# A change to a kernel

A Trainium2 kernel in raw Bass. Each change is traced through the code before it is run; then its result is given, and at the end why.

## The inputs

From the reference program:

~~~python
kernel_name = 'mk_decoder_preln_d2_seqx_r8_1fea44'
~~~

The reference program's inputs, by name, type and shape:

~~~text
x: float32 [4, 256, 256]
ctx_1024: float32 [4, 256, 128]
L0_attn_Wq: float32 [256, 256]
L0_attn_Wk: float32 [64, 256]
L0_attn_Wv: float32 [64, 256]
L0_attn_Wo: float32 [256, 256]
L0_xattn_in_proj_w: float32 [256, 128]
L0_xattn_conv_w: float32 [256, 1, 4]
L0_xattn_conv_b: float32 [256]
L0_xattn_x_proj_w: float32 [40, 256]
L0_xattn_dt_proj_w: float32 [256, 8]
L0_xattn_dt_proj_b: float32 [256]
L0_xattn_A_log: float32 [256, 16]
L0_xattn_D: float32 [256]
L0_ffn_gate_w: float32 [704, 256]
L0_ffn_up_w: float32 [704, 256]
L0_ffn_down_w: float32 [256, 704]
L0_ffn_gate_s: float32 [704]
L0_ffn_up_s: float32 [704]
L0_ffn_down_s: float32 [256]
L1_attn_w_qkv: float32 [3072, 256]
L1_attn_w_o: float32 [256, 2048]
L1_attn_qn_g: float32 [128]
L1_attn_qn_b: float32 [128]
L1_attn_kn_g: float32 [128]
L1_attn_kn_b: float32 [128]
L1_xattn_in_proj_w: float32 [256, 128]
L1_xattn_conv_w: float32 [256, 4]
L1_xattn_conv_b: float32 [256]
L1_xattn_x_proj_w: float32 [40, 256]
L1_xattn_dt_proj_w: float32 [256, 8]
L1_xattn_dt_proj_b: float32 [256]
L1_xattn_A_log: float32 [256, 16]
L1_xattn_D: float32 [256]
L1_ffn_Wr: float32 [32, 256]
L1_ffn_br: float32 [32]
L1_ffn_W1: float32 [32, 128, 256]
L1_ffn_W2: float32 [32, 256, 128]
L1_ffn_Ws1: float32 [256, 256]
L1_ffn_Ws2: float32 [256, 256]
~~~

## The kernel

This version passes the check below. Parts that the changes do not touch are left out, as marked.

~~~python
from contextlib import ExitStack
import concourse.bass as bass
import numpy as np
from concourse import mybir
F32 = mybir.dt.float32
BF16 = mybir.dt.bfloat16
F32R = mybir.dt.float32r
I32 = mybir.dt.int32
ALU = mybir.AluOpType
ACT = mybir.ActivationFunctionType
AX = mybir.AxisListType
P = 128
B, S, HID = 4, 256, 256
T = B * S
NT = T // P
HC = HID // P
DM, DI, DS, DC, DR = 128, 256, 16, 4, 8
# ... lines 18 to 40 left out
PK_DB = PK_CB + DT
# ... lines 42 to 55 left out
class Chain:
    def __init__(self, eng, sem):
        self.eng, self.sem, self.n = eng, sem, 0
    def step(self, ins):
        self.n += 1
        ins.then_inc(self.sem, 1)
        return self.n
    def wait(self, mark=None):
        self.eng.wait_ge(self.sem, self.n if mark is None else mark)
    def link(self, ins):
        self.step(ins)
        self.wait()
def build(nc, io, out):
    ctx = ExitStack()
    with ctx:
        def sb(name, shape, dt=F32):
            return ctx.enter_context(nc.sbuf_tensor(name, shape, dt))
        def sem(name):
            return ctx.enter_context(nc.semaphore(name))
        X = sb("X", [P, NT, HID])
        hidden_base = nc.sbuf_base
        H = sb("H", [P, NT, HID])
        hT = sb("hT", [P, HC, T])
        ctx_base = -(-nc.sbuf_base // 32) * 32
        ctxp = sb("ctxp", [P, B, S + DC - 1])
        pk_base = -(-nc.sbuf_base // 32) * 32
        pkb = sb("pkb", [P, PK_N])
        pk = [pkb, pkb]
        skip = sb("skip", [P, 2, DT])
        dtw = [sb(f"dtw{l}", [DR, DI]) for l in range(2)]
        LW = [pk[l][:, PK_CW:PK_CW + DC * DI].rearrange("p (k n) -> p k n", k=DC) for l in range(2)]
        scan_base = nc.sbuf_base
        DEL = sb("DEL", [P, DT, T])
        DU = sb("DU", [P, DT, T])
        ACC = sb("ACC", [P, DT, T])
        U = ACC
        dA = [sb(f"dA{s}", [P, DT, T]) for s in range(2)]
        hS = [sb(f"hS{s}", [P, DT, T]) for s in range(2)]
        BCb = [sb(f"BCb{s}", [P, 2, HALF]) for s in range(SB_LOADS)]
        def ring(tiles, g):
            k = g % RING
            flat = tiles[k // 2][:].rearrange("p d t -> p (d t)")
            return flat[:, DT * HALF * (k % 2):DT * HALF * (k % 2) + DT * HALF].rearrange("p (d t) -> p d t", d=DT)
        def qring(tiles, q):
            k = q % (HRING if tiles is hS else DRING)
            flat = tiles[k // 4][:].rearrange("p d t -> p (d t)")
            return flat[:, DT * S * (k % 4):DT * S * (k % 4) + DT * S].rearrange("p (d t) -> p d t", d=DT)
        def qbc(q):
            k = q % BRING
            flat = BCb[k // 2][:].rearrange("p r t -> p (r t)")
            return flat[:, 2 * S * (k % 2):2 * S * (k % 2) + 2 * S].rearrange("p (r t) -> p r t", r=2)
        batch = lambda b: slice(S * b, S * b + S)
        pair = lambda pr: slice(HALF * pr, HALF * pr + HALF)
        prep = lambda k: (k // 2, k % 2)
        def split(name, place, shape):
            return nc.alloc_sbuf_tensor_at(name, shape, F32R, offset=scan_base + place * DT * T * 4)
        def part(name, shape, offset):
            return nc.alloc_sbuf_tensor_at(name, shape, F32R, offset=offset)
        w1_homes = [pk_base, scan_base + 4 * DT * T * 6 + 4096, scan_base + 4 * DT * T * 4,
                    scan_base + 4 * DT * T * 4 + 4096, scan_base + 4 * DT * T * 7 + 4096 * 3, ctx_base]
        W1h = [part(f"W1h{n}", [P, HC, 512], w1_homes[n]) for n in range(6)]
        H1h = [part(f"H1h{hf}", [P, HC, HALF], hidden_base + 4096 * hf) for hf in range(2)]
        H1l = part("H1l", [P, HC, T], hidden_base + 4 * NT * HID)
        hTh, hTl = split("hTh", 0, [P, HC, T]), split("hTl", 1, [P, HC, T])
        MHh, MHl = split("MHh", 2, [P, 2, T]), split("MHl", 3, [P, 2, T])
        Wh, Wl = split("Wh", 4, [P, WRING, 512]), split("Wl", 5, [P, WRING, 512])
        negA = sb("negA", [P, DT * DS])
        cbh = sb("cbh", [P, DT])
        ident = sb("ident", [P, P])
        identb = sb("identb", [P, P], BF16)
        mask0 = sb("mask0", [P, W0 + P], BF16)
        mask1 = sb("mask1", [P, 3 * P], BF16)
        tabs = sb("tabs", [P, 6, 2, D1])
        lnst = sb("lnst", [P, NT, 6])
# ... lines 130 to 135 stand in the diff
        WO1 = WA[:, 0:H1 * HID].rearrange("p (h n) -> p h n", h=H1)
        fsc = sb("fsc", [P, 3, NI])
        dsc = sb("dsc", [P, HID])
        wb_base = nc.sbuf_base
        WB = sb("WB", [P, HC, NQ1 + 2 * NK1])
        WQKV0 = WB[:, 0, 0:HC * NQKV0].rearrange("p (c n) -> p c n", c=HC)
        WO0 = WB[:, 0, HC * NQKV0:HC * NQKV0 + HC * HID].rearrange("p (c n) -> p c n", c=HC)
        WE = [WB[:, 0, 512 * s:512 * s + 512] for s in range(WRING)]
        WS = [WB[:, 1, 512 * s:512 * s + 512] for s in range(2)]
        WRT = WB[:, 1, 1024:1024 + HC * E].rearrange("p (c e) -> p c e", c=HC)
        BR = WB[0:E, 1, 1024 + HC * E:1024 + HC * E + 1]
        W1l = part("W1l", [P, HC, NQ1 + 2 * NK1], wb_base)
        wmean = sb("wmean", [P, HC, H1 + KV1])
        arena = sb("arena", [P, 48 * 256])
        kb = 256
        def ar(k0, n):
            return arena[:, int(k0 * kb):int(k0 * kb) + n]
        Q0 = ar(0, NT * NQKV0).rearrange("p (t n) -> p t n", t=NT)
        RA = ar(12, NT * NQK0).rearrange("p (t n) -> p t n", t=NT)
        RB = ar(22, NT * NQK0).rearrange("p (t n) -> p t n", t=NT)
        SQ0 = ar(12, NT * NQKV0)
        K40 = ar(12, NT * KV0 * P).rearrange("p (t g n) -> p t g n", t=NT, g=KV0)
        cos0 = ar(32, 2 * NQK0).rearrange("p (h n) -> p h n", h=2)
        sin0 = ar(35, 2 * NQK0).rearrange("p (h n) -> p h n", h=2)
        qT0 = ar(32, KV0 * T).rearrange("p (g t) -> p g t", g=KV0)
        kT0 = ar(40, KV0 * T).rearrange("p (g t) -> p g t", g=KV0)
        TH0 = [ar(12 + 2.5 * i, 2 * (W0 + P)).rearrange("p (r n) -> p r n", r=2) for i in range(2)]
        PT0 = [WB[:, 1, 4 * S * i:4 * S * i + 4 * S].rearrange("p (r k q) -> p r k q", r=2, k=2) for i in range(2)]
        st0 = ar(30, 4 * NT * NQKV0 // D0).rearrange("p (i n) -> p i n", i=4)
        V0 = ar(20, NT * (2 * D0 + 1)).rearrange("p (t n) -> p t n", t=NT)
        rden0 = sb("rden0", [P, 4])
        O0 = tabs.rearrange("p a b c -> p (a b c)")[:, 0:S]
        aT0 = hT
        QK0, QKV0 = Q0[:, :, 0:NQK0], Q0.rearrange("p t (n d) -> p (t n) d", d=D0)
        nh0 = NT * NQKV0 // D0
        heads0 = lambda a: a.unsqueeze(2).broadcast_to([P, nh0, D0])
        tb0 = lambda a: a.rearrange("p (b h) n -> p b h n", h=2)
        def temps(k):
            if k == 1:
                two = lambda a: a.rearrange("p (d t) -> p d t", d=DT)
                return (two(ar(38, 1024)), two(ar(42, 1024)), two(WB[:, 0, 2048:3072]), ar(46, 512)[0:DR + 2 * DS, :])
            i = k % 2
# ... lines 178 to 193 left out
        jst = sb("jst", [P, 2, 3, 8])
        nm1 = sb("nm1", [P, 2, 2])
        sum1 = sb("sum1", [P, 2, 2])
        rc1 = sb("rc1", [P, 2, 2])
# ... lines 198 to 232 left out
        names = """act_chain dve_chain pool_chain init lw_ready conv_mm conv_tanh u_half u_ready xdbl_mm xdbl_copied bc_stored0 bc_stored1
            dtpre_mm sp_abs sp_max sp_exp sp_one sp_ln delta_ready du_ready skip_ready da_cols_zero da_ready dbu_ready scan_done c_ready acc_mm y_out
            ln_mv ln_rstd ln_h ln_tr_mm ln_tr_act ln_tr_dve qkv0_mm qkv0_copied rope0_cos rope0_sin rope0_add rope0_mean rope0_rot rope0_sq rope0_rs rope0_done v0_ready k4_ready tr0_mm tr0_copied
            s0_mm s0_tanh s0_exp pv0_mm pv0_copied pv0_tr at0_den at0_ready a_tr_mm a_tr_act a_tr_dve o0_mm x_new fsc_ready gate_tanh gate_h gate_mm gate_t nega_exp nega_ready pt0_fill
# ... lines 237 to 247 left out
        TR_LNS = [0, 2, 3, 5]
# ... lines 249 to 255 left out
        def _(sp):
            sp.dma_start(ctxp[:], io["ctxp"]).then_inc(ld["ctx"], 16)
            sp.dma_start(pk[0][:], io["pk0"]).then_inc(ld["pk0"], 16)
            sp.dma_start(X[:], xr).then_inc(ld["x"], 16)
# ... lines 260 to 296 left out
            sp.wait_ge(s["o0_mm"], 2)
            sp.dma_start(WDN, io["wdn"]).then_inc(ld["wdn"], 16)
            sp.dma_start(rope1, io["rope1"]).then_inc(ld["rope1"], 16)
            sp.dma_start(gains, io["gains"]).then_inc(ld["rope1"], 16)
            sp.dma_start(WB[:], io["wqkv1"]).then_inc(ld["wqkv1"], 16)
            for q in range(QSTEPS):
                load_bq(q)
            sp.wait_ge(s["job_mm"], len(JOB))
            sp.wait_ge(s["v_mm"], B)
            for i in range(2):
                sp.dma_start(WS[i], io["we"][E + i]).then_inc(ld["shared"], 16)
            sp.dma_start(WRT, io["wrt"]).then_inc(ld["route"], 16)
            sp.dma_start(BR, io["br"]).then_inc(ld["route"], 16)
            for e in range(WRING):
                sp.dma_start(WE[e], io["we"][e]).then_inc(ld_we[e], 16)
            sp.wait_ge(s["gate_stored"], 16)
            for e in range(WRING):
                sp.dma_start(GB[e], gate_dram[e].partition_broadcast(P)).then_inc(ld_gb[e], 16)
            with sp.Fori(1, E // WRING, 1) as i:
                for k in range(WRING):
                    sp.wait_ge(s["m_lo"], WRING * i + (k - WRING + 3))
                    sp.dma_start(WE[k], io["we"][bass.ds(WRING * i + k, 1)].rearrange("a p n -> (a p) n")).then_inc(ld_we[k], 16)
                    sp.dma_start(GB[k], gate_dram[bass.ds(WRING * i + k, 1)].rearrange("a t -> (a t)").partition_broadcast(P)).then_inc(ld_gb[k], 16)
            for hf in range(2):
                sp.wait_ge(s["x_new"], XN_GATE1 + 1 + hf)
                sp.dma_start(outr[:, 4 * hf:4 * hf + 4, :], X[:, 4 * hf:4 * hf + 4, :]).then_inc(s["out_done"], 16)
            sp.wait_ge(s["out_done"], 32)
        W1_V, W1_K = 5, 4
        W1_ORDER = [W1_V, W1_K, 0, 1, 2, 3]
        @block.gpsimd
        def _(pool):
            gp = nc.gpsimd
            ch = Chain(pool, s["pool_chain"])
            gp.memset(mhalf[:], -0.5).then_inc(s["init"], 1)
            floor = float(np.exp(np.float32(-SOFTCAP)))
            for i in range(2):
                gp.memset(PT0[i][:, :, 0, W0:S], floor).then_inc(s["pt0_fill"], 1)
                gp.memset(PT0[i][:, :, 1, 0:P], floor).then_inc(s["pt0_fill"], 1)
            pool.wait_ge(s["init"], 1)
            def ln_rstd(L, halves=(0, 1)):
                for hf in halves:
# ... lines 338 to 344 stand in the diff
                    pool.wait_ge(s["dbu_ready"], LAYER_STEPS + q + 2)
                pool.wait_ge(ld_bq[q % BRING], bq_count(q))
                h = qring(hS, q)
                gp.tensor_tensor(h, h, qbc(q)[:, 1:2, :].broadcast_to([P, DT, S]), ALU.mult).then_inc(s["c_ready"], 1)
            def zero_cols(l, slot):
                k = 3 if l else 0
                if slot == 0:
                    for pr in range(2 if l else 1):
                        pool.wait_ge(s[f"bc_stored{pr}"], 16 * (l + 1))
                    pool.wait_ge(s["dtpre_mm"], k + 1)
                else:
                    pool.wait_ge(s["delta_ready"], k + 1)
                gp.memset(dA[slot][:].rearrange("p d (b s) -> p (d b) s", b=B)[:, :, 0:1], 0.0).then_inc(s["da_cols_zero"], 1)
            ln_rstd(0)
            zero_cols(0, 0)
            zero_cols(0, 1)
            def times_c(g):
                pool.wait_ge(s["scan_done"], g + 1)
                pool.wait_ge(s["dbu_ready"], g + 2)
                pool.wait_ge(ld_bc[g % SB_LOADS], 16 * (g // SB_LOADS + 1))
                h = ring(hS, g)
                gp.tensor_tensor(h, h, BCb[g % SB_LOADS][:, 1:2, :].broadcast_to([P, DT, HALF]), ALU.mult).then_inc(s["c_ready"], 1)
            for g in POOL_STEPS:
                if g == 6:
                    pool.wait_ge(s["rope0_done"], 1)
                    gp.memset(V0[:, :, D0:D0 + 1], 1.0).then_inc(s["pt0_fill"], 1)
                times_c(g)
            ln_rstd(1)
            ln_rstd(2)
            pool.wait_ge(ld["wdn"], 16)
            pool.wait_ge(ld["ffn"], 48)
            for i in range(NI):
                m = mlen(i)
                gp.tensor_tensor(WDN[0:m, i, :], WDN[0:m, i, :], dsc[0:m, :], ALU.mult).then_inc(s["wdn_ready"], 1)
            pool.wait_ge(s["w1_mean"], 1)
            for c in range(HC):
                w = WB[:, c, 0:NQ1 + NK1].rearrange("p (h d) -> p h d", d=D1)
                gp.tensor_tensor(w, w, wmean[:, c, :].unsqueeze(2).broadcast_to([P, H1 + KV1, D1]), ALU.add).then_inc(s["w1_centered"], 1)
            def w1_low(k):
                n = W1_ORDER[k]
                pool.wait_ge(s["w1_hi"], k + 1)
                w = WB[:, :, 512 * n:512 * n + 512]
                gp.tensor_tensor(W1l[:, :, 512 * n:512 * n + 512], w, W1h[n][:].bitcast(F32), ALU.subtract).then_inc(s["w1_lo"], 1)
# ... lines 388 to 397 left out
            ln_rstd(3, (0,))
# ... lines 399 to 402 left out
            ln_rstd(3, (1,))
            w1_low(5)
            def job(j):
                pool.wait_ge(s["job_sum"], j + 1)
                st = jst[:, j % 2]
                ch.link(gp.tensor_scalar(st[:, 1, :], st[:, 0, :], 1.0 / D1, 1e-5, ALU.mult, ALU.add))
                gp.tensor_tensor(st[:, 2, :], st[:, 1, :], mhalf[:], ALU.pow).then_inc(s["job_rstd"], 1)
# ... lines 410 to 415 left out
            ln_rstd(4)
            def w_low(x, src):
                slot = x % WRING
                gp.tensor_tensor(Wl[:, slot, :], src, Wh[:, slot, :].bitcast(F32), ALU.subtract).then_inc(s["w_lo"], 1)
            def hid_low(p):
                gp.tensor_tensor(MHl[:, p, :], MH[p], MHh[:, p, :].bitcast(F32), ALU.subtract).then_inc(s["m_lo"], 1)
# ... lines 422 to 424 left out
            ln_rstd(5)
            pool.wait_ge(s["h_hi"], 2)
            z = slice(512, 1024)
            gp.tensor_tensor(hTl[:, :, z], hT[:, :, z], hTh[:, :, z].bitcast(F32), ALU.subtract).then_inc(s["h_lo_pool"], 1)
# ... lines 429 to 447 left out
        def _(act):
            sc = nc.scalar
            ch = Chain(act, s["act_chain"])
            def conv_tanh(k, d):
# ... lines 452 to 456 left out
                sc.activation(DEL[:, d, pair(pr)], ps[:, CONV_BANK[l] + 2 * pr + d, :], ACT.Tanh,
                              bias=cbh[:, d:d + 1], scale=0.5).then_inc(s["conv_tanh"], 1)
            def u_half(k, d):
# ... lines 460 to 462 left out
                sc.activation(DU[:, d, pair(pr)], ps[:, CONV_BANK[l] + 2 * pr + d, :], ACT.Identity,
                              bias=cbh[:, d:d + 1], scale=0.5).then_inc(s["u_half"], 1)
# ... lines 465 to 475 left out
            def softplus(k):
# ... lines 477 to 479 left out
                for d in range(DT):
                    sc.activation(e[:, d, :], ps[:, CONV_BANK[l] + 2 * pr + d, :], ACT.Abs,
                                  bias=pk[l][:, PK_DB + d:PK_DB + d + 1]).then_inc(s["sp_abs"], 1)
                act.wait_ge(s["sp_abs"], DT * (k + 1))
                sc.activation(e, e, ACT.Exp, scale=-1.0).then_inc(s["sp_exp"], 1)
                if k == 0:
                    return
                for d in range(DT):
                    sc.activation(DEL[:, d, pair(pr)], ps[:, CONV_BANK[l] + 2 * pr + d, :], ACT.Relu,
                                  bias=pk[l][:, PK_DB + d:PK_DB + d + 1]).then_inc(s["sp_max"], 1)
                act.wait_ge(s["sp_exp"], k + 1)
                sc.activation(one, e, ACT.Identity, bias=1.0).then_inc(s["sp_one"], 1)
            def softplus_ln(k):
                e, ln = temps(k)[0], temps(k)[2]
                act.wait_ge(s["sp_exp"], k + 1)
                sc.activation(ln, e, ACT.Ln, bias=1.0).then_inc(s["sp_ln"], 1)
# ... lines 496 to 509 left out
            def ssm_da(g, tiles=range(DT)):
# ... lines 511 to 519 left out
                for d in tiles:
                    sc.activation(bands2(ring(dA, g)[:, d, :]), bands2(DEL[:, d, pair(pr)]), ACT.Exp,
                                  scale=negA[:, d * DS + n:d * DS + n + 1]).then_inc(s["da_ready"], 1)
            def ssm_daq(q, tiles=range(DT)):
# ... lines 524 to 531 left out
                for d in tiles:
                    sc.activation(qring(dA, q)[:, d, 1:S], DEL[:, d, S * b + 1:S * b + S], ACT.Exp,
                                  scale=negA[:, d * DS + n:d * DS + n + 1]).then_inc(s["da_ready"], 1)
# ... lines 535 to 592 left out
                sc.copy(K40[:, :, g, :].rearrange("p t (r d) -> p t r d", d=D0),
                        Q0[:, :, c:c + D0].unsqueeze(2).broadcast_to([P, NT, 4, D0])).then_inc(s["k4_ready"], 1)
            for g in range(KV0):
                c = NQK0 + D0 * g
                sc.copy(V0[:, :, (D0 + 1) * g:(D0 + 1) * g + D0], Q0[:, :, c:c + D0]).then_inc(s["v0_ready"], 1)
            steps_to(10)
            for i in range(8):
                if i == 5:
                    steps_to(11)
                act.wait_ge(s["tr0_mm"], i + 1)
                g, part, hf = i // 4, (i // 2) % 2, i % 2
                dst = (qT0, kT0)[part][:, g, 512 * hf:512 * hf + 512]
                if i == 0:
                    act.wait_ge(s["bc_stored1"], 16)
                    act.wait_ge(s["delta_ready"], 2)
                sc.copy(dst, ps[:, i % 4, :]).then_inc(s["tr0_copied"], 1)
            def a_tr_copy(hf):
                act.wait_ge(s["a_tr_mm"], 2 * hf + 1)
                sc.copy(aT0[:, 0, 512 * hf:512 * hf + 512], ps[:, 2, :]).then_inc(s["a_tr_act"], 1)
            def pv0_copy(u):
                act.wait_ge(s["pv0_mm"], u + 1)
                if u:
                    act.wait_ge(s["pv0_tr"], u)
                sc.copy(O0, ps[:, 2, 0:S]).then_inc(s["pv0_copied"], 1)
            for u in range(UNITS0):
                act.wait_ge(s["s0_mm"], u + 1)
                if u >= 2:
                    act.wait_ge(s["s0_exp"], 2 * (u - 1))
                sc.activation(TH0[u % 2], ps[:, 0:2, 0:W0 + P], ACT.Tanh, scale=SCORE0).then_inc(s["s0_tanh"], 1)
                act.wait_ge(s["s0_tanh"], u + 1)
                act.wait_ge(s["pt0_fill"], 5)
                if u >= 2:
                    act.wait_ge(s["pv0_mm"], u - 1)
                pt = PT0[u % 2]
                sc.activation(pt[:, :, 0, 0:W0], TH0[u % 2][:, :, 0:W0], ACT.Exp, scale=SOFTCAP).then_inc(s["s0_exp"], 1)
                sc.activation(pt[:, :, 1, P:S], TH0[u % 2][:, :, W0:W0 + P], ACT.Exp, scale=SOFTCAP).then_inc(s["s0_exp"], 1)
                if u:
                    pv0_copy(u - 1)
                    if u - 1 == A_TR_UNIT:
                        a_tr_copy(0)
                steps_to(AT0_AT[u] + 1)
# ... lines 634 to 641 stand in the diff
            gate_tanh(0)
            y_copy(1)
            neg_a(1)
# ... lines 645 to 650 stand in the diff
            step = iter(range(Q_IN_FFN))
            for j in range(2 * NI):
                m = mlen(j // 2)
                act.wait_ge(s["f_mm"], j + 1)
                act.wait_ge(s["fsc_ready"], 1)
                if j >= 2:
                    act.wait_ge(s["f_hid"], 2 * (j - 1))
                sc.activation(fth[j % 2][0:m, :], ps[0:m, 2 * (j % 2), :], ACT.Tanh,
                              scale=fsc[0:m, 2, j // 2:j // 2 + 1]).then_inc(s["f_tanh"], 1)
                if j == PREP_XDBL:
                    xdbl_copy(2)
                    xdbl_copy(3)
                if j == PREP_DT:
                    softplus(2)
                if j == PREP_DT + 1:
                    softplus(3)
                if j == PREP_DT + 2:
                    softplus_ln(2)
                    softplus_ln(3)
                if j == PREP_DT + 5:
                    d_u(2)
                    d_u(3)
                if j in W1_AT:
                    w1_high(W1_AT.index(j))
                if j in FFN_SSM_AT:
                    ssm_daq(next(step))
                    ssm_daq(next(step))
            for q in step:
                ssm_daq(q)
                if q in W1_AFTER:
                    w1_high(len(W1_AT) + W1_AFTER.index(q))
            hidden_high(0)
            def job_sq(j):
                act.wait_ge(s["job_mm"], j + 1)
                if j >= 2:
                    act.wait_ge(s["job_sum"], j)
                k = job_bank(j)
                sc.activation(job_s(j), ps[:, k:k + 2, :], ACT.Square).then_inc(s["job_sq"], 1)
            def job_copy(b, i, x):
                j = JOB[b, i]
                dst = KT[b % 2] if i == 0 else QT[(4 * b + i - 1) % 2]
                act.wait_ge(s["job_tr_mm"], 2 * j + x + 1)
# ... lines 693 to 703 left out
            def exp1(u):
# ... lines 705 to 708 left out
                sc.activation(P1[p][:, 0:P], ps[:, 2 + p, 0:P], ACT.Exp, scale=-1.0, bias=nm1[:, p, 0:1],
                              accum_out=sum1[:, p, 0:1]).then_inc(s["s1_exp"], 1)
                sc.activation(P1[p][:, P:3 * P], ps[:, 2 + p, P:3 * P], ACT.Exp, scale=-1.0, bias=nm1[:, p, 1:2],
# ... lines 712 to 716 left out
                sc.mul(P1[p][:, P:3 * P], P1[p][:, P:3 * P], rc1[:, p, 1:2]).then_inc(s["s1_norm"], 1)
            def pt_copy(u):
                act.wait_ge(s["pt1_mm"], u + 1)
                if u >= 2:
                    act.wait_ge(s["pv1_mm"], u - 1)
                sc.copy(PT1[u % 2], ps[:, 4, 0:3 * P]).then_inc(s["pt1_copied"], 1)
            def at_copy(u):
                act.wait_ge(s["pv1_mm"], u + 1)
                if u >= 2:
                    act.wait_ge(s["o1_mm"], u - 1)
                sc.copy(aT1[u % 2], ps[:, 4, 0:S]).then_inc(s["at1_copied"], 1)
            for kind, a in ATT1_PLAN:
                if kind == "vc":
                    v_copy(a)
                elif kind == "ln1":
                    hidden_high(1)
                elif kind == "wo1":
                    act.wait_ge(s["fd_mm"], 4)
                    act.dma_start(WO1, io["wo1"]).then_inc(ld["wo1"], 16)
                elif kind == "sq":
                    job_sq(JOB[a])
                elif kind == "trc":
                    job_copy(*a)
                elif kind == "exp":
                    exp1(a)
                elif kind == "norm":
                    norm1(a)
                elif kind == "ptc":
                    pt_copy(a)
                elif kind == "at":
                    at_copy(a)
                elif kind == "da":
                    ssm_daq(a[0], (a[1],))
                elif kind == "y":
                    yq_copy(a)
            gate_tanh(1)
            def w_high(x, src):
                sc.copy(Wh[:, x % WRING, :], src).then_inc(s["w_hi"], 1)
            act.wait_ge(ld["shared"], 32)
            for x in range(2):
                w_high(x, WS[x])
# ... lines 758 to 763 stand in the diff
                act.wait_ge(s["ln_tr_act"], 6 + hf + 1)
                z = slice(512 * hf, 512 * hf + 512)
                sc.copy(hTh[:, :, z], hT[:, :, z]).then_inc(s["h_hi"], 1)
            def relu(p):
                sc.activation(MR[p], ps[:, 2 * p:2 * p + 2, :].rearrange("p a b -> p (a b)"), ACT.Relu).then_inc(s["m_relu"], 1)
            def hid_high(p):
                sc.copy(MHh[:, p, :], MH[p]).then_inc(s["m_hi"], 1)
            act.wait_ge(ld["route"], 32)
            sc.mul(BR, BR, -1.0).then_inc(s["r_bias"], 1)
            act.wait_ge(s["r_mm"], 1)
            act.wait_ge(s["r_bias"], 1)
            sc.activation(rET, ps[0:E, 4:6, :].rearrange("p a b -> p (a b)"), ACT.Exp, scale=-1.0, bias=BR).then_inc(s["r_exp"], 1)
            for x in range(2):
                act.wait_ge(s["m_mm"], x + 1)
                relu(x)
                act.wait_ge(s["m_relu"], x + 1)
                sc.activation(MH[x], MR[x], ACT.Square).then_inc(s["m_sq"], 1)
                act.wait_ge(s["m_sq"], x + 1)
                hid_high(x)
            act.wait_ge(s["gt_mm"], 1)
            sc.copy(gT, ps[0:E, 2:4, :].rearrange("p a b -> p (a b)")).then_inc(s["gt_copied"], 1)
            act.wait_ge(s["gt_copied"], 1)
            act.dma_start(gate_dram, gT).then_inc(s["gate_stored"], 16)
            def expert(e, k, load_count, ahead=True, first=False):
                act.wait_ge(s["m_mm"], e + 3)
                if not first:
                    act.wait_ge(s["m_hid"], e - 1)
                relu(k % 2)
                act.wait_ge(s["m_out"], e + 1)
                if ahead:
                    act.wait_ge(ld_we[(k + 2) % WRING], load_count)
                    w_high(k, WE[(k + 2) % WRING])
                act.wait_ge(s["m_hid"], e + 1)
                hid_high(k % 2)
            for e in range(WRING):
                expert(e, e, 16 * ((e + 2) // WRING + 1), first=(e < 2))
            with act.Fori(1, E // WRING - 1, 1) as i:
                for k in range(WRING):
                    expert(WRING * i + k, k, 16 * i + (16 if k < 2 else 32))
            for e in range(E - WRING, E):
                expert(e, e % WRING, 16 * ((e + 2) // WRING + 1), ahead=(e + 2 < E))
        @block.vector
        def _(dve):
# ... lines 807 to 835 left out
            def delta_round(k):
# ... lines 837 to 839 left out
                if k == 0:
                    ch.link(v.tensor_scalar(one, e, 1.0, None, ALU.add))
# ... lines 842 to 845 left out
                ch.link(v.scalar_tensor_tensor(flat(one), flat(one), -1.0, flat(e), ALU.add, ALU.subtract))
# ... lines 847 to 907 left out
            def ln_stats(L, hf):
                tiles = range(4 * hf, 4 * hf + 4)
                for t in tiles:
                    if L == 0:
                        dve.wait_ge(ld["x"], 16)
                    elif L == 4:
                        dve.wait_ge(s["x_new"], XN_FFN + t // 2 + 1)
                    else:
                        dve.wait_ge(s["x_new"], XN[L] - 1 + hf)
                    ch.step(v.bn_stats(lnst[:, t, :], X[:, t, :]))
                base = ch.n - 4
                for k, t in enumerate(tiles):
                    ch.wait(base + k + 1)
                    v.bn_aggr(lnmv[:, t, :], lnst[:, t, :]).then_inc(s["ln_mv"], 1)
            def ln_apply(L, hf):
                dve.wait_ge(s["ln_rstd"], 2 * L + hf + 1)
                for t in range(4 * hf, 4 * hf + 4):
                    v.tensor_scalar(H[:, t, :], X[:, t, :], lnmv[:, t, 0:1], lnrs[:, t:t + 1], ALU.subtract,
                                    ALU.mult).then_inc(s["ln_h"], 1)
# ... lines 927 to 938 left out
            def residual(bank0, ready, count, hf):
                dve.wait_ge(s[ready], count)
                x = X[:, 4 * hf:4 * hf + 4, :].rearrange("p t d -> p (t d)")
                v.tensor_tensor(x, x, ps[:, bank0 + 2 * hf:bank0 + 2 * hf + 2, :].rearrange("p a b -> p (a b)"),
                                ALU.add).then_inc(s["x_new"], 1)
            def fd_residual(hf):
                dve.wait_ge(s["fd_mm"], 2 * hf + 2)
                x = X[:, 4 * hf:4 * hf + 4, :].rearrange("p t d -> p (t d)")
                k = FD_BANK[hf]
                v.tensor_tensor(x, x, ps[:, k:k + 2, :].rearrange("p a b -> p (a b)"), ALU.add).then_inc(s["x_new"], 1)
            both = (0, 1)
            lw(0)
            for hf in both:
# ... lines 952 to 954 left out
            for hf in both:
                ln_apply(0, hf)
# ... lines 957 to 961 left out
            for hf in both:
# ... lines 963 to 985 left out
            ch.link(v.tensor_reduce(st0[:, 0, :], QKV0, AX.X, ALU.add))
# ... lines 987 to 991 left out
            dve.wait_ge(s["rope0_sq"], 1)
            ch.link(v.tensor_reduce(st0[:, 1, :], SQ0.rearrange("p (n d) -> p n d", d=D0), AX.X, ALU.add))
            ch.link(v.tensor_scalar(st0[:, 1, :], st0[:, 1, :], 1.0 / D0, 1e-6, ALU.mult, ALU.add))
            ch.link(v.tensor_single_scalar(st0[:, 2, :].bitcast(I32), st0[:, 1, :].bitcast(I32), 1, ALU.arith_shift_right))
            ch.link(v.tensor_scalar(st0[:, 2, :].bitcast(I32), st0[:, 2, :].bitcast(I32), -1.0, float(0x5F3759DF), ALU.mult, ALU.add))
            for k in range(3):
                ch.link(v.tensor_tensor(st0[:, 3, :], st0[:, 2, :], st0[:, 2, :], ALU.mult))
                ch.link(v.scalar_tensor_tensor(st0[:, 3, :], st0[:, 3, :], -0.5, st0[:, 1, :], ALU.mult, ALU.mult))
                last = v.scalar_tensor_tensor(st0[:, 2, :], st0[:, 3, :], 1.5, st0[:, 2, :], ALU.add, ALU.mult)
                if k < 2:
                    ch.link(last)
            last.then_inc(s["rope0_rs"], 1)
            dve.wait_ge(s["rope0_rs"], 1)
            v.tensor_tensor(QKV0, QKV0, heads0(st0[:, 2, :]), ALU.mult).then_inc(s["rope0_done"], 1)
            def at0(u):
                b, g, rp = unit0(u)
                dve.wait_ge(s["pv0_tr"], u + 1)
                if u:
                    dve.wait_ge(s["at0_ready"], u)
                o = ps[:, 3, 0:S].rearrange("p (h d) -> p h d", d=2 * D0)
                v.reciprocal(rden0[:], o[:, :, D0 - g]).then_inc(s["at0_den"], 1)
                dve.wait_ge(s["at0_den"], u + 1)
                c = P * g + 2 * D0 * rp
                v.tensor_tensor(H[:, 2 * b:2 * b + 2, c:c + 2 * D0].rearrange("p t (r d) -> p t r d", d=D0),
                                o[:, :, D0 * g:D0 * g + D0].rearrange("p (t r) d -> p t r d", t=2),
                                rden0[:].rearrange("p (t r) -> p t r", t=2).unsqueeze(3).broadcast_to([P, 2, 2, D0]),
                                ALU.mult).then_inc(s["at0_ready"], 1)
            def a_tr_copy(hf):
                dve.wait_ge(s["a_tr_mm"], 2 * hf + 2)
                v.tensor_copy(aT0[:, 1, 512 * hf:512 * hf + 512], ps[:, 3, :]).then_inc(s["a_tr_dve"], 1)
            for g in range(6, LAYER_STEPS - 4):
                ssm_step(g)
                for u in range(UNITS0):
                    if AT0_AT[u] == g:
                        at0(u)
                        if u == A_TR_UNIT:
                            a_tr_copy(0)
            lw(1)
            ssm_step(LAYER_STEPS - 4)
            a_tr_copy(1)
            ssm_step(LAYER_STEPS - 3)
            for hf in both:
# ... lines 1034 to 1041 stand in the diff
                    dve.wait_ge(s["gate_tanh"], 2 * l + hf + 1)
                    flat = H[:, 4 * hf:4 * hf + 4, :].rearrange("p a b -> p (a b)")
                    v.scalar_tensor_tensor(flat, hT[:, hf, :], 1.0, flat, ALU.add, ALU.mult).then_inc(s["gate_h"], 1)
                for hf in both:
                    dve.wait_ge(s["gate_mm"], 2 * l + hf + 1)
                    h, x = H[:, 4 * hf:4 * hf + 4, :], X[:, 4 * hf:4 * hf + 4, :]
                    if l:
                        dve.wait_ge(s["y_out"], 2 + 2 * (hf + 1))
                        for k in range(2):
                            last = v.scalar_tensor_tensor(h[:, 2 * k:2 * k + 2, :], ps[:, 2 * hf + k, :].rearrange("p (j n) -> p j n", j=2),
                                                          0.5, ACC[:, :, batch(2 * hf + k)], ALU.mult, ALU.mult)
                        last.then_inc(s["gate_t"], 1)
                    else:
                        dve.wait_ge(s["y_out"], hf + 1)
                        two = lambda a: a.rearrange("p (k j) n -> p k (j n)", k=2)
                        v.scalar_tensor_tensor(two(h), ps[:, 2 * hf:2 * hf + 2, :], 0.5, ACC[:, :, pair(hf)], ALU.mult,
                                               ALU.mult).then_inc(s["gate_t"], 1)
                    dve.wait_ge(s["gate_t"], 2 * l + hf + 1)
# ... lines 1060 to 1067 stand in the diff
                for d in range(DT):
                    u_calc(k, d)
            dve.wait_ge(ld["ffn"], 48)
            ch.link(v.tensor_scalar(fsc[:, 2, :], fsc[:, 0, :], 0.5, None, ALU.mult))
            v.tensor_tensor(fsc[:, 1, :], fsc[:, 1, :], fsc[:, 2, :], ALU.mult).then_inc(s["fsc_ready"], 1)
            def w1_means():
                dve.wait_ge(ld["wqkv1"], 16)
                for c in range(HC):
                    ch.step(v.tensor_reduce(wmean[:, c, :], WB[:, c, 0:NQ1 + NK1].rearrange("p (h d) -> p h d", d=D1), AX.X, ALU.add))
                ch.wait()
                v.tensor_scalar(wmean[:], wmean[:], -1.0 / D1, None, ALU.mult).then_inc(s["w1_mean"], 1)
            def tables():
                dve.wait_ge(ld["rope1"], 32)
                for x in range(2):
                    row = lambda i: gains[:, 4 * x + i, :].unsqueeze(1).broadcast_to([P, 2, D1])
                    cs, sn = rope1[:, 2 * x, :, :], rope1[:, 2 * x + 1, :, :]
                    t = lambda i: tabs[:, 3 * x + i, :, :]
                    ch.step(v.tensor_tensor(t(0), cs, row(0), ALU.mult))
                    ch.step(v.tensor_tensor(t(1), sn, row(2), ALU.mult))
                    ch.step(v.tensor_tensor(t(2), cs, row(1), ALU.mult))
                    ch.link(v.tensor_tensor(sn, sn, row(3), ALU.mult))
                    last = v.tensor_tensor(t(2), t(2), sn, ALU.add)
                    ch.step(last)
                ch.wait()
            step = iter(range(Q_IN_FFN))
            for j in range(2 * NI):
                m, i, hf = mlen(j // 2), j // 2, j % 2
                dve.wait_ge(s["fsc_ready"], 1)
                dve.wait_ge(s["f_tanh"], j + 1)
                v.scalar_tensor_tensor(ft1[j % 2][0:m, :], fth[j % 2][0:m, :], 1.0, ps[0:m, 2 * (j % 2), :], ALU.add,
                                       ALU.mult).then_inc(s["f_hid"], 1)
                dve.wait_ge(s["f_hid"], 2 * j + 1)
                v.scalar_tensor_tensor(hid0[0:m, i, 512 * hf:512 * hf + 512], ps[0:m, 2 * (j % 2) + 1, :], fsc[0:m, 1, i:i + 1],
                                       ft1[j % 2][0:m, :], ALU.mult, ALU.mult).then_inc(s["f_hid"], 1)
                if j == 1:
                    w1_means()
                if j == PREP_DT:
                    tables()
                if j == PREP_DT + 1:
                    delta_round(2)
                if j == PREP_DT + 2:
                    delta_round(3)
# ... lines 1110 to 1121 left out
            ln_apply(3, 0)
# ... lines 1123 to 1141 left out
            def job_sum(b, i):
# ... lines 1143 to 1146 left out
                v.tensor_reduce(jst[:, j % 2, 0, :], job_s(j).rearrange("p t (h d) -> p (t h) d", d=D1), AX.X, ALU.add).then_inc(s["job_sum"], 1)
# ... lines 1148 to 1157 left out
                                               tabs[:, 3 * x + 2, t, :], ALU.mult, ALU.add).then_inc(s["job_rope"], 1)
            def max1(u):
                p = u % 2
                if u == 0:
                    dve.wait_ge(ld["masks"], 48)
                dve.wait_ge(s["s1_mm"], u + 1)
                if u >= 2:
                    dve.wait_ge(s["s1_exp"], 2 * (u - 1))
                for k, z in enumerate((slice(0, P), slice(P, 3 * P))):
                    sc = ps[:, 2 + p, z]
                    last = v.tensor_tensor_reduce(sc, sc, mask1[:, z], -1.0, 3.0e38, ALU.add, ALU.min, nm1[:, p, k:k + 1])
                last.then_inc(s["s1_max"], 1)
            def rc(u):
                p = u % 2
                dve.wait_ge(s["s1_exp"], 2 * (u + 1))
                if u >= 2:
                    dve.wait_ge(s["s1_norm"], 2 * (u - 1))
                v.reciprocal(rc1[:, p, :], sum1[:, p, :]).then_inc(s["s1_rc"], 1)
            for kind, a in ATT1_PLAN:
                if kind == "rot":
                    job(*a)
                elif kind == "apply1":
                    ln_apply(3, 1)
                elif kind == "ln1":
                    hidden_parts(1)
                elif kind == "sum":
                    job_sum(*a)
                elif kind == "rope":
                    job_rope(*a)
                elif kind == "max":
                    max1(a)
                elif kind == "norm":
                    rc(a)
                elif kind == "dbu":
                    dbq(a)
                elif kind == "scan":
                    scanq(a)
                elif kind == "res":
                    dve.wait_ge(s["o1_mm"], H1 * (a + 1))
                    x = X[:, 2 * a:2 * a + 2, :].rearrange("p t d -> p (t d)")
                    v.tensor_tensor(x, x, ps[:, 5, :], ALU.add).then_inc(s["x_new"], 1)
            for hf in both:
# ... lines 1200 to 1210 stand in the diff
            dve.wait_ge(s["h_hi"], 1)
            v.tensor_tensor(hTl[:, :, z], hT[:, :, z], hTh[:, :, z].bitcast(F32), ALU.subtract).then_inc(s["h_lo_dve"], 1)
            for z in (rGW, rMS, rT8, rE8):
                ch.step(v.memset(z, -1.0))
            dve.wait_ge(s["r_tr"], 1)
            v.tensor_scalar(rS, ps[:, 6, 0:NT * E].rearrange("p (t e) -> p t e", t=NT), 1.0, None, ALU.add).then_inc(s["r_sum"], 1)
            dve.wait_ge(s["r_sum"], 1)
            ch.link(v.reciprocal(rS, rS))
            q4 = rS.rearrange("p t (g e) -> p (t g) e", e=EPG)
            col = lambda i: q4[:, :, i]
            ch.step(v.tensor_tensor(rg[0], col(0), col(1), ALU.max))
            ch.step(v.tensor_tensor(rg[1], col(0), col(1), ALU.min))
            ch.step(v.tensor_tensor(rg[2], col(2), col(3), ALU.max))
            ch.link(v.tensor_tensor(rg[3], col(2), col(3), ALU.min))
            ch.step(v.tensor_tensor(rg[4], rg[0], rg[2], ALU.max))
            ch.step(v.tensor_tensor(rg[5], rg[0], rg[2], ALU.min))
            ch.link(v.tensor_tensor(rg[1], rg[1], rg[3], ALU.max))
            ch.link(v.tensor_tensor(rg[1], rg[1], rg[5], ALU.max))
            ch.link(v.tensor_tensor(rGW[:, :, 0:G], rg[4].rearrange("p (t g) -> p t g", g=G),
                                    rg[1].rearrange("p (t g) -> p t g", g=G), ALU.add))
            for t in range(NT):
                ch.step(v.max(rM8[:, t, :], rGW[:, t, 0:G]))
            ch.wait()
            ch.link(v.tensor_copy(rT8[:, :, 0:KG], rM8[:, :, 0:KG]))
            for t in range(NT):
                ch.step(v.match_replace(rGM[:, t, :], rT8[:, t, :], rGW[:, t, :], -2.0))
            ch.wait()
            ch.link(v.tensor_scalar(rGM, rGM, -2.0, None, ALU.is_equal))
            ch.link(v.tensor_tensor(rW.rearrange("p t (g e) -> p t g e", e=EPG), rS.rearrange("p t (g e) -> p t g e", e=EPG),
                                    rGM[:, :, 0:G].unsqueeze(3).broadcast_to([P, NT, G, EPG]), ALU.mult))
            ch.link(v.tensor_copy(rMS[:, :, 0:E], rW))
            for t in range(NT):
                ch.step(v.max(rM8[:, t, :], rMS[:, t, 0:E]))
            ch.wait()
            ch.link(v.tensor_copy(rE8[:, :, 0:K], rM8[:, :, 0:K]))
            for t in range(NT):
                ch.step(v.match_replace(rME[:, t, :], rE8[:, t, :], rMS[:, t, :], -2.0))
            ch.wait()
            ch.link(v.tensor_scalar(rME, rME, -2.0, None, ALU.is_equal))
            ch.link(v.tensor_tensor(rW, rS, rME[:, :, 0:E], ALU.mult))
            ch.link(v.tensor_reduce(rsum[:, 0, :], rW, AX.X, ALU.add))
            ch.link(v.tensor_scalar(rsum[:, 0, :], rsum[:, 0, :], 1e-20, None, ALU.add))
            ch.link(v.reciprocal(rsum[:, 1, :], rsum[:, 0, :]))
            ch.link(v.tensor_tensor(rW, rW, rsum[:, 1, :].unsqueeze(2).broadcast_to([P, NT, E]), ALU.mult))
# ... lines 1255 to 1265 left out
            for hf in both:
                residual(4, "m_last", hf + 1, hf)
        @block.tensor
        def _(pe):
# ... lines 1270 to 1326 left out
            def ln_tr(i, halves=(0, 1)):
                L = TR_LNS[i]
                for hf in halves:
                    pe.wait_ge(s["ln_h"], NT * L + 4 * hf + 4)
                    for c in range(HC):
                        for t in range(4):
                            last = tr(ps[:, TR_BANK[i][hf] + c, P * t:P * t + P], H[:, 4 * hf + t, P * c:P * c + P], ident[:])
# ... lines 1334 to 1408 left out
            def a_tr(hf):
                pe.wait_ge(s["at0_ready"], UNITS0 if hf else A_TR_UNIT + 1)
                for c in range(HC):
                    for t in range(4):
                        last = tr(ps[:, 2 + c, P * t:P * t + P], H[:, 4 * hf + t, P * c:P * c + P], ident[:])
# ... lines 1414 to 1435 left out
            def o0(hf):
# ... lines 1437 to 1442 left out
                last.then_inc(s["o0_mm"], 1)
# ... lines 1444 to 1451 left out
            def gate_tr(l):
                for hf in range(2):
                    pe.wait_ge(s["gate_h"], 2 * l + hf + 1)
                    for j in range(4):
                        for d in range(DT):
                            c = 256 * (j % 2) + P * d
                            last = tr(ps[:, 2 * hf + j // 2, c:c + P], H[:, 4 * hf + 2 * (j // 2) + d, P * (j % 2):P * (j % 2) + P], ident[:])
# ... lines 1459 to 1778 left out
    before = {}
    for one, two in zip(claims, claims[1:]):
        before[two] = one
# ... lines 1782 to 1785 left out
def _layout(i):
# ... lines 1787 to 1795 left out
    for l in range(2):
        q = lambda n: a[f"L{l}_xattn_{n}"]
# ... lines 1798 to 1810 left out
    o["skip"] = np.stack([chan(a[f"L{l}_xattn_D"]) for l in range(2)], 1)
    sc = np.zeros((2, NI * P), f)
# ... lines 1813 to 1855 left out
~~~

## The check

Each version is built for the chip and then run in the instruction-level simulator with its race detector on. The run must end, and the outputs must be finite and agree with the reference within bounds. A version can fail by a data race, a semaphore race, a deadlock, NaN or inf, wrong values, a read of memory that it has not written, or a refusal by the build. The simulator fills memory that was never written with NaN and refuses most reads of bytes that still belong to an earlier tile.

## Change 1, to the kernel above

~~~diff
--- before.py
+++ after.py
@@ -130,6 +130,9 @@
         lnmv = sb("lnmv", [P, NT, 2])
         lnve = sb("lnve", [P, NT])
         lnrs = sb("lnrs", [P, NT])
+        lnneg = sb("lnneg", [P, NT])
+        lnoff = sb("lnoff", [P, NT])
+        ACT_LNS = (1, 2, 4, 5)
         mhalf = sb("mhalf", [P, NT])
         WA = sb("WA", [P, H1 * HID])
         WGU = WA[:, 0:HC * 2 * INTER].rearrange("p (c n) -> p c n", c=HC)
@@ -338,7 +341,12 @@
                     z = slice(4 * hf, 4 * hf + 4)
                     pool.wait_ge(s["ln_mv"], NT * L + 4 * hf + 4)
                     ch.link(gp.tensor_scalar(lnve[:, z], lnmv[:, z, 1], 1e-5, None, ALU.add))
-                    gp.tensor_tensor(lnrs[:, z], lnve[:, z], mhalf[:, z], ALU.pow).then_inc(s["ln_rstd"], 1)
+                    if L in ACT_LNS:
+                        ch.step(gp.tensor_scalar(lnneg[:, z], lnmv[:, z, 0], -1.0, None, ALU.mult))
+                        ch.link(gp.tensor_tensor(lnrs[:, z], lnve[:, z], mhalf[:, z], ALU.pow))
+                        gp.tensor_tensor(lnoff[:, z], lnneg[:, z], lnrs[:, z], ALU.mult).then_inc(s["ln_rstd"], 1)
+                    else:
+                        gp.tensor_tensor(lnrs[:, z], lnve[:, z], mhalf[:, z], ALU.pow).then_inc(s["ln_rstd"], 1)
             def times_cq(q):
                 pool.wait_ge(s["scan_done"], LAYER_STEPS + q + 1)
                 if q not in Q_GROUP_ENDS:
@@ -634,8 +642,15 @@
             pv0_copy(UNITS0 - 1)
             steps_to(LAYER_STEPS - 1)
             a_tr_copy(1)
+            def ln_apply(L, hf):
+                act.wait_ge(s["ln_rstd"], 2 * L + hf + 1)
+                for t in range(4 * hf, 4 * hf + 4):
+                    sc.activation(H[:, t, :], X[:, t, :], ACT.Identity, bias=lnoff[:, t:t + 1],
+                                  scale=lnrs[:, t:t + 1]).then_inc(s["ln_h"], 1)
             def gate_tanh(l):
                 for hf in range(2):
+                    if 3 * l + 1 in ACT_LNS:
+                        ln_apply(3 * l + 1, hf)
                     act.wait_ge(s["ln_h"], NT * (3 * l + 1) + 4 * hf + 4)
                     sc.activation(hT[:, hf, :], H[:, 4 * hf:4 * hf + 4, :].rearrange("p a b -> p (a b)"), ACT.Tanh,
                                   scale=0.5).then_inc(s["gate_tanh"], 1)
@@ -645,6 +660,10 @@
             for k in (2, 3):
                 for d in range(DT):
                     conv_tanh(k, d)
+                    if k == 3 and d == 0:
+                        ln_apply(2, 0)
+                if k == 3:
+                    ln_apply(2, 1)
                 for d in range(DT):
                     u_half(k, d)
             ln_tr_copy(1)
@@ -758,6 +777,8 @@
             for x in range(2, 4):
                 act.wait_ge(ld_we[x - 2], 16)
                 w_high(x, WE[x - 2])
+            for hf in range(2):
+                ln_apply(5, hf)
             ln_tr_copy(3)
             for hf in range(2):
                 act.wait_ge(s["ln_tr_dve"], 6 + hf + 1)
@@ -1034,8 +1055,6 @@
                 residual(0, "o0_mm", hf + 1, hf)
                 ln_stats(1, hf)
             ssm_step(LAYER_STEPS - 2)
-            for hf in both:
-                ln_apply(1, hf)
             ssm_step(LAYER_STEPS - 1)
             def gate(l):
                 for hf in both:
@@ -1060,8 +1079,6 @@
                     v.tensor_tensor(x, x, h, ALU.add).then_inc(s["x_new"], 1)
                     ln_stats(2 + 3 * l, hf)
             gate(0)
-            for hf in both:
-                ln_apply(2, hf)
             for hf in both:
                 ln_tr_copy(1, hf)
             for k in (2, 3):
@@ -1200,11 +1217,7 @@
                 ln_stats(4, hf)
             dve.wait_ge(s["job_mm"], len(JOB))
             dve.wait_ge(s["v_mm"], B)
-            for hf in both:
-                ln_apply(4, hf)
             gate(1)
-            for hf in both:
-                ln_apply(5, hf)
             for hf in both:
                 ln_tr_copy(3, hf)
             z = slice(0, 512)
~~~

### Trace

1. The hunks in order.
 - Allocation: `lnneg` and `lnoff`, [P, NT] fp32 (32 bytes per partition each), and `ACT_LNS = (1, 2, 4, 5)`.
 - Pool `ln_rstd`: for those L it also forms `lnoff = -mean * rstd`, then increments `ln_rstd`.
 - ACT before `gate_tanh`: a new `ln_apply` (X, lnoff, lnrs to H, increments `ln_h`), called for L=1 and L=4 inside `gate_tanh`.
 - ACT conv loop: `ln_apply(2, 0)` after `conv_tanh(3, 0)`, and `ln_apply(2, 1)` before `u_half(3, ·)`.
 - ACT tail: `ln_apply(5, hf)` before `ln_tr_copy(3)`.
 - DVE: the `ln_apply` calls for L=1, 2, 4 and 5 are removed.

2. Pool arithmetic. The first `ch.link` covers lnve. Then `ch.step(... lnneg ...)` is followed by `ch.link(... ALU.pow)`. Chain.wait uses `self.n`, which counts both instructions, so lnneg and lnrs are both complete before lnoff reads them. The increment sits on lnoff, the last of the three. ACT computes X*rstd - mean*rstd, which equals (X - mean)*rstd up to rounding. Both pointer operands are [P, 1] fp32 in SBUF, and the Trainium skill's ScalarE page allows per-partition scale and bias. GpSimd touches no PSUM here. The growth is 64 bytes, and the 32-byte sizes keep later offsets aligned to the element.

3. Can pool overwrite lnoff or lnrs while ACT still reads them? For L=2, hf=0, pool waits `ln_mv` 20. That comes from `ln_stats(2, 0)` in `gate(0)`, behind `dve.wait_ge(s["gate_tanh"], 1)` and then 2. ACT increments gate_tanh after waiting `ln_h` 12 (then 16), which its own applies completed. L=5 after L=4 repeats this with gate_tanh 3 and 4. L=3 after L=2 passes through the transposes of both halves and the FFN. L=4 after L=3 has `ln_apply(3, ·)` on DVE ahead of `ln_stats(4, ·)`; DVE's bn_aggr results are waited on by pool. The same chains cover pool's reading of lnmv against DVE's next write.

4. `ln_h` now has two incrementing engines. Counts: L=0 DVE 1-8, L=1 ACT 9-16, L=2 ACT 17-24, L=3 DVE 25-32, L=4 ACT 33-40, L=5 ACT 41-48. Could one engine's increments arrive among another's? L=1 follows L=0 through the data path of attention 0. L=3 follows L=2 because the FFN needs both transposed halves. L=4 on ACT follows `hidden_high(1)` in the plan, which needs L=3's second half. The groups do not mix.

5. H as ACT's new output, L=1. PE's `a_tr` reads H before o0. ACT waits `ln_rstd` 3, hence `ln_mv` 12, hence `residual(0, "o0_mm", 1, 0)`. For half 0, tiles 0-3 were transposed before o0(0); half 1 has o0_mm 2. H is safe.

6. hT at L=1 is sharper. `gate_tanh(0)` with hf=0 writes `hT[:, 0, :]`, all 1024 columns, and `aT0 = hT` is what o0 reads. o0 for the second half reads `aT0[:, 0, 512:1024]`. Formerly DVE's `ln_apply(1, 0)` came after both residuals, so ln_h 12 implied o0_mm 2. Now ln_rstd 3 directly implies only o0_mm 1. Does anything else order ACT's write after o0(1)?
 Pool reaches `ln_rstd(1)` only after every `times_c(g)` in POOL_STEPS, and each waits `scan_done` g+1 and `dbu_ready` g+2. DVE's order is ssm_step(LAYER_STEPS - 3), both residuals (o0_mm 1, then 2), ssm_step(LAYER_STEPS - 2). If the last pool step needs a dbu or scan from ssm_step(LAYER_STEPS - 2), ln_rstd 3 again implies o0_mm 2.
 POOL_STEPS and ssm_step are left out. The old code bounds them: its `ln_apply(1, 0)` sat after ssm_step(LAYER_STEPS - 2) and before the last step, so pool's last wait is met by the end of ssm_step(LAYER_STEPS - 2). That fits a pool step ending there but does not prove it. This place stays open.

7. L=1, hf=1 writes `hT[:, 1, :]` after ln_rstd 4, thus after o0_mm 2. DVE's later in-place H and X updates in `gate(0)` wait gate_tanh, which follows ACT's H write and X reads.

8. L=2. Could ACT's H write meet the `tensor_tensor(x, x, h)` read? `ln_stats(2, hf)` waits x_new, so that add is complete before ln_mv. gate_tr's read of H precedes gate_mm, which DVE waited for.
 Deadlock: DVE's `ln_tr_copy(1, hf)` now depends on ACT passing conv_tanh(2, ·), u_half(2, ·) and conv_tanh(3, ·). DVE's u_calc for k=2 and 3 comes later. Those tanh and half results go to DEL and DU slices `pair(pr)`, distinct for pr 0 and 1, with banks `CONV_BANK[l] + 2 * pr + d` also distinct, so printed addresses give no need for u_calc. PE's order of conv 2 and 3 against `ln_tr(1)` is left out. ACT already ran both convs before its own `ln_tr_copy(1)`, which fits conv first.

9. L=4. `H1h` lies at `hidden_base + 4096 * hf`, 4096 bytes each, exactly over H, and H1l over hT. DVE keeps its waits on `job_mm` len(JOB) and `v_mm` B, but these no longer guard the H write. Does ACT have its own? `job_sq(j)` holds `act.wait_ge(s["job_mm"], j + 1)`, and the plan runs `sq` before `gate_tanh(1)`. The plan's `vc` entries copy V out of PSUM on ACT, their wait being left out. The at_copy waits on pv1_mm also come later than the products they consume, and PE matmuls complete in order. ACT is therefore past those reads. X for batches 2 and 3 is a different slice from what ln_apply(4, 0) reads.

10. L=5. ACT performs w_high 0 to 3 before `ln_apply(5, ·)`, so any pool w_low before `ln_rstd(5)` has its w_hi. gate(1)'s `y_out` values 4 and 6 come from the plan's `y` entries, ahead on ACT. DVE then waits in `ln_tr_copy(3, hf)` for ACT's applies, which need only gate(1), already issued. No cycle closes.

11. Weighing. No certain fault appears in the printed lines. The riskiest new access is tanh half 0 over `hT[:, 0, :]` against o0(1)'s read. The line expected to close it is `pool.wait_ge(s["dbu_ready"], g + 2)` in the last pool step, through DVE's o0_mm 2 wait. If pool's last step ends earlier, a data race is the first failure. A deadlock through PE's conv order ranks below it. The forecast is a pass, with the data race as the main alternative.

Verdict before the run: it passes the check (chance of passing: 57 in 100).

### Result

The version failed with a data race.

~~~text
RaceCondition: Single-core race (core 0)
WRITE(hT) without proper synchronization with prior op READ(hT) which is PE instruction #545, but this WRITE is only synchronized with PE instructions through #544.
Prior Instruction I-6099 :  PE Matmult wait:S[a_tr_dve]>=2 out=[dt.float32@ps_set+1024:[[4096, 128], [1, 256]]] in=[dt.float32@WB_set+768:[[6144, 128], [1, 256]], dt.float32@hT_set+512:[[2048, 128], [1, 128]]] start_tensor_calc=True stop_tensor_calc=False tile_size=(128, 128) tile_position=(0, 0) 
Current Instruction I-1449 : ACT Activation wait:S[ln_h]>=12 out=[dt.float32@hT_set:[[2048, 128], [1, 1024]]] in=[dt.float32@H_set:[[2048, 128], [1, 1024]], 0, 0.5, 0] func=ActivationFunctionType.Tanh  update:S[gate_tanh]++1
~~~

## Trying a fix

Step 6 left this open: tanh at `ln_h` 12 writes `hT[:, 0, :]` while PE #545 reads `hT`+512, ordered only through #544. Waiting for both halves' `ln_rstd` restores `o0_mm` 2 here, and the whole-`gate` order formerly ahead of the L=2 and L=5 applies.

~~~diff
--- before.py
+++ after.py
@@ -644,5 +644,5 @@
             a_tr_copy(1)
             def ln_apply(L, hf):
-                act.wait_ge(s["ln_rstd"], 2 * L + hf + 1)
+                act.wait_ge(s["ln_rstd"], 2 * L + 2)
                 for t in range(4 * hf, 4 * hf + 4):
                     sc.activation(H[:, t, :], X[:, t, :], ACT.Identity, bias=lnoff[:, t:t + 1],
~~~

`ln_rstd` 4 needs `ln_mv` 16, which follows the second residual and its `o0_mm` 2 wait, so tanh half 0 comes after every read by o0. For L=2 and L=5 the half-1 statistics need only both `gate_tanh` counts and y copies already issued, so no cycle should close. The remaining risks are PE's left-out convolution order against `ln_tr(1)` and the L=4 reads formerly covered by `v_mm`; both weigh less than the closed fault. Chance of passing: 77 in 100.

The patched version passed the check.

The run confirms that `ln_rstd` 4 orders the write; the patched version was not run on a chip. It cures the fault but adds more order than needed: at L=1, 2, 4 and 5 half 0 no longer overlaps half 1's statistics. An `o0_mm` 2 wait in `gate_tanh(0)` would be narrower. The forecast's "need only" is false: `gate` also waits for `gate_mm`.

## Why change 1 failed

A count protects only what was ordered before its increment. `aT0 = hT`, and DVE formerly issued `ln_apply(1, 0)` behind both `residual(0, "o0_mm", hf + 1, hf)` calls, so its increments carried both halves. The Trainium skill's architecture page says that engines synchronize only through semaphores and that unsynced concurrent access is a real hazard. On a chip, o0 could therefore read tanh values.

The trace in hindsight. Step 6 found the exact pair, computed that `ln_rstd` 3 "directly implies only o0_mm 1", and left the place open. Step 11 then forecast a pass on "the line expected to close it", `pool.wait_ge(s["dbu_ready"], g + 2)`. That assumed that the last pool step waits for something DVE issues after the second residual, though step 6 had said that the old order "fits" this "but does not prove it". The run showed that no such order reached the write.

POOL_STEPS is left out, so the incidental guard could not be excluded by reading, but nothing printed established it.

Step 5's "H is safe" holds for half 0 through `o0_mm` 1; treating hT as a separate question was right. Step 9's case for V rests partly on `vc` waits that are left out, as it says itself; its other support there is that the products behind `pv1_mm` consume V. The patched version adds no `v_mm` wait on ACT and passes.

To carry over. When an instruction moves to another engine, list what its old place ordered before it and before everything that waits for its count. For each such order that a conflicting access still needs (here the reads of `aT0 = hT` before the tanh), find a wait or a chain of waits that still carries it.
